# A change to a kernel

A Trainium2 kernel in Tile. Each change is traced through the code before it is run; then its result is given, and at the end why.

## The inputs

From the reference program:

~~~python
kernel_name = 'mk_prb_d2_jaxref_r4_85ad11'
~~~

The reference program's inputs, by name, type and shape:

~~~text
L0_attn_encodings: float32 [8, 1024, 256]
L0_attn_attn_W: float32 [256, 768]
L0_attn_attn_b: float32 [768]
L0_attn_out_W: float32 [256, 256]
L0_attn_out_b: float32 [256]
L0_ffn_router_w: float32 [256, 8]
L0_ffn_router_b: float32 [8]
L0_ffn_expert_w: float32 [8, 256, 256]
L0_ffn_expert_b: float32 [8, 256]
L1_attn_W1: float32 [512, 256]
L1_attn_b1: float32 [512]
L1_attn_W2: float32 [256, 512]
L1_attn_b2: float32 [256]
L1_attn_Wq: float32 [256, 256]
L1_attn_Wk: float32 [256, 256]
L1_attn_Wv: float32 [256, 256]
L1_attn_Wo: float32 [256, 256]
L1_ffn_W_exp: float32 [256, 1024]
L1_ffn_b_exp: float32 [1024]
L1_ffn_up_weights: float32 [10, 512, 2, 2]
L1_ffn_up_bias: float32 [1024]
L1_ffn_down_weights: float32 [10, 512, 2, 2]
L1_ffn_W_con: float32 [1024, 256]
L1_ffn_b_con: float32 [256]
L1_ffn_down_bias: float32 [256]
~~~

## The kernel

This version passes the check below. Parts that the changes do not touch are left out, as marked.

~~~python
import math
from collections import deque
from contextlib import ExitStack
import concourse.bass as bass
import concourse.tile as tile
from concourse import mybir
from concourse._compat import with_exitstack
F32 = mybir.dt.float32
U32 = mybir.dt.uint32
AF = mybir.ActivationFunctionType
ALU = mybir.AluOpType
AX = mybir.AxisListType
NB = 8
NTOK = 1024
D = 256
P = 128
NT = NTOK // P
NH = 16
NE = 8
DH = 1024
NST = 10
LN_EPS = 1e-5
EPS = 1e-6
MASKED = -10000.0
C_ID, C_NEG, C_TRI, C_CLAMP, C_CNT, C_DESC, C_ETA, C_KONE, C_MINE = (
    0, 128, 256, 384, 392, 400, 408, 410, 412,
)
C_UPTO, C_STEP, C_SLOT, C_ROW, C_END = 414, 478, 486, 502, 503
NS = NT + NE - 1
# ... lines 30 to 45 stand in the diff
    def piece(self, lane):
        task = lane[0]
        got = next(task.gen, None)
        self.holder = None
        if got is None:
# ... lines 51 to 58 stand in the diff
        return got
    def release(self):
        while self.holder is not None:
# ... lines 62 to 78 stand in the diff
            self.lent, self.spare = self.spare and self.holder is not None, False
            count += got > 0.0
            spent += got
        return budget - spent
    def rate(self):
        most, cost = 0.0, 0.0
        for task in sorted((t for x in self.lanes for t in x), key=lambda t: t.due):
            cost += max(task.cost, 0.0)
# ... lines 87 to 101 stand in the diff
                return
            self.release()
            moved = 0.0
# ... lines 105 to 111 stand in the diff
                        self.release()
        raise AssertionError(f"{late[0][0].gen} waits for what comes later")
class Ring:
    def __init__(self, n):
        self.n, self.users = n, []
    def has(self, count=1):
# ... lines 118 to 126 stand in the diff
def two_layers(ctx: ExitStack, tc: tile.TileContext, a: dict, out: bass.AP):
    nc = tc.nc
    PE, DVE, ACT, POOL, SP = nc.tensor, nc.vector, nc.scalar, nc.gpsimd, nc.sync
    const = ctx.enter_context(tc.tile_pool(name="const", bufs=1))
    work = ctx.enter_context(tc.tile_pool(name="work", bufs=2))
    small = ctx.enter_context(tc.tile_pool(name="small", bufs=2))
    ps_sc = ctx.enter_context(tc.tile_pool(name="ps_sc", bufs=3, space=bass.MemoryType.PSUM))
    ps_av = ctx.enter_context(tc.tile_pool(name="ps_av", bufs=1, space=bass.MemoryType.PSUM))
    ps_ms = ctx.enter_context(tc.tile_pool(name="ps_ms", bufs=1, space=bass.MemoryType.PSUM))
# ... lines 136 to 142 stand in the diff
        turn[0] += 1
        if alone[0] and turn[0] % 4 or fill.spare:
            return pair_bank(name)[:, 0, :]
        return ps_ms.tile([P, 512], F32, tag="ms", name=name)
    def load(name, shape, src):
        t = const.tile(shape, F32, tag=name, name=name)
# ... lines 149 to 152 left out
    def load_x(b):
        t = work.tile([P, NT, D], F32, tag="x", name=f"x_{b}", bufs=3)
# ... lines 155 to 159 left out
    tri = cst[:, C_TRI : C_TRI + P]
    clamp = cst[:, C_CLAMP : C_CLAMP + NT]
    count = cst[:, C_CNT : C_CNT + NT]
# ... lines 163 to 171 left out
    xs = {0: load_x(0)}
# ... lines 173 to 176 left out
    streamed = Ring(2)
    def stream(name):
        return work.tile([P, 2048], F32, tag="wst", name=name)
    xs[1], xs[2] = load_x(1), load_x(2)
# ... lines 181 to 195 left out
    mixed_d = tc.dram_tile([NS * P, D], F32, name="mixed_d")
    ones = const.tile([P, P], F32, tag="ones", name="ones")
    POOL.memset(ones, 1.0)
    half = const.tile([P, NT], F32, tag="half", name="half")
    POOL.memset(half, 0.5)
    nhalf = const.tile([P, NT], F32, tag="nhalf", name="nhalf")
    POOL.memset(nhalf, -0.5)
    masked = const.tile([P, 1], F32, tag="masked", name="masked")
    POOL.memset(masked, MASKED)
    all_vals = []
    for i in range(2):
        t = const.tile([P, NT, 8, 3, 16], F32, tag=f"vals{i}", name=f"vals{i}")
        POOL.memset(t[:, :, :, 1, :], 1.0)
        all_vals.append(t)
    negmax, negmax_h = [], []
    for par in range(2):
        t = const.tile([P, 4, P], F32, tag=f"negmax{par}", name=f"negmax{par}")
        POOL.memset(t, 0.0)
        negmax.append(t)
        negmax_h.append(t.rearrange("p t (h r) -> p t h r", r=32)[:, :, :, free_row[par]])
    zero = work.tile([P, NS * D // 2], F32, tag="h", name="zero")
    POOL.memset(zero, 0.0)
    slots = sorted_d[:, :].rearrange("(p j) d -> p (j d)", p=P)
    for i in range(2):
        SP.dma_start(slots[:, i * NS * D // 2 : (i + 1) * NS * D // 2], zero)
    downb = small.tile([P, D], F32, tag="bf", name="downb", bufs=3)
    SP.dma_start(downb, a["downb"].partition_broadcast(P))
    POOL.tensor_tensor(conb, conb, downb, ALU.add)
    FULL = 855.0
# ... lines 225 to 228 left out
    def stats(x, t, st, mv):
        DVE.bn_stats(st[:, t, :], x[:, t, :])
        DVE.bn_aggr(mv[:, t, :], st[:, t, :])
    def layernorm(x, xn, n, mv=None):
        if mv is None:
            st, mv = new_stats(n)
# ... lines 235 to 252 stand in the diff
                for i in range(4):
                    PE.transpose(
                        ps[:, i * P : (i + 1) * P], src[:, 4 * h + i, c * P : (c + 1) * P], ident
                    )
                copy = DVE.tensor_copy if c == 0 else ACT.copy
                copy(dst[:, c, h * 512 : (h + 1) * 512], ps)
                yield 4 * MOVE
    def project(ps, w, cols, rhs, h, both=(0, 1)):
        for c in both:
            PE.matmul(
# ... lines 263 to 265 left out
    def both(tag, n):
        return [
            work.tile([P, NTOK], F32, tag=f"{tag}{par}", name=f"{tag}{par}_{n}", bufs=1 + par)
            for par in range(2)
        ]
    class Attention:
# ... lines 272 to 275 left out
        def begin(self, g):
            n = self.n
            self.mm[g] = small.tile([P, NT, 4, 2], F32, tag="mm", name=f"mm_{n}_{g}", bufs=3)
            if self.causal:
                POOL.memset(self.mm[g][:, 0:4, :, 1], -3.0e38)
                self.e[g] = small.tile([P, NT, 4], F32, tag="e", name=f"e_{n}_{g}", bufs=3)
        def first(self, g):
            items = []
            for t in range(NT):
                top = (t + 1) * P if self.causal else NTOK
# ... lines 286 to 290 left out
        def max_step(self, g, t, k, w, pr):
            qT, kT, mm = self.q[g], self.k[g], self.mm[g]
            sc = pair_bank(f"mx_{self.n}_{g}_{t}_{k}_{pr}")
            for j in range(2):
                r = 32 * (2 * pr + j)
                PE.matmul(
# ... lines 297 to 305 left out
        def maxima(self, g, h):
# ... lines 307 to 317 left out
            DVE.tensor_scalar(neg, mx, -1.0, None, ALU.mult)
            ACT.activation(e, mx, AF.Exp, bias=masked, scale=-0.25)
            DVE.tensor_scalar(e, e, 1.0, None, ALU.min)
        def put_max(self, g, h):
            ps = pair_bank(f"nm_{self.n}_{g}_{h}")[:, 0, :]
            for i in range(4):
                PE.transpose(ps[:, i * P : (i + 1) * P], negmax[g % 2][:, i, :], ident)
            q = self.q[g][:, h * 512 : (h + 1) * 512]
            DVE.tensor_tensor(q, ps, q, ALU.add)
        def exp_step(self, g, h, kt, pr):
# ... lines 328 to 330 left out
            for j in range(2):
                r = 32 * (2 * pr + j)
                PE.matmul(
# ... lines 334 to 336 left out
            p = work.tile(
                [P, 2, 512], F32, tag="p", name=f"p_{self.n}_{g}_{h}_{kt}_{pr}", bufs=4
            )
            ACT.activation(p[:, :, c0:], sc[:, :, c0:], AF.Exp, scale=0.25)
            if self.causal and kt >= 4 * h:
                POOL.affine_select(
# ... lines 343 to 348 left out
        def last(self, h):
            return 4 * h + 3 if self.causal else NT - 1
        def weigh(self, g, h, av, kt, p2):
            c0, odd = self.skip(h, kt), g % 2
            for i in range(4):
                PE.matmul(
# ... lines 355 to 359 left out
                    start=(kt == 0), stop=(kt == self.last(h)),
                )
        def norm_out(self, g, h, av):
            u = work.tile([P, 512], F32, tag="u", name=f"u_{self.n}_{g}_{h}", bufs=1)
            ACT.copy(u, av)
            return u
        def norm(self, g, h, u):
            n, odd = self.n, g % 2
            if g == 0:
                self.on[h] = work.tile([P, 4, D], F32, tag="on", name=f"on_{n}_{h}")
            ps = pair_bank(f"ut_{n}_{g}_{h}")[:, 0, :]
            for i in range(4):
                PE.transpose(ps[:, i * P : (i + 1) * P], u[:, i * P : (i + 1) * P], ident)
# ... lines 373 to 379 left out
            if self.causal:
                eh = self.e[g][:, 4 * h : 4 * h + 4, :]
                es = work.tile([P, 4, 4, 16], F32, tag="es", name=f"es_{n}_{g}_{h}", bufs=1)
                POOL.tensor_tensor(
                    es, mine_of(self.later[:, 4 * h : 4 * h + 4, :]),
                    eh.unsqueeze(3).to_broadcast([P, 4, 4, 16]), ALU.mult,
                )
                ec = small.tile([P, 4, 4], F32, tag="ec", name=f"ec_{n}_{g}_{h}")
                POOL.tensor_tensor(
                    ec, eh, count[:, 4 * h : 4 * h + 4].unsqueeze(2).to_broadcast([P, 4, 4]),
                    ALU.mult,
# ... lines 391 to 396 left out
            DVE.tensor_tensor(
                mine_of(self.on[h]), num, rc.unsqueeze(3).to_broadcast([P, 4, 4, 16]), ALU.mult
            )
        def outputs(self, h):
            self.oT = work.tile([P, 2, 512], F32, tag="oT", name=f"oT_{self.n}_{h}", bufs=1)
            for c in range(2):
                ps = bank(f"ot_{self.n}_{h}_{c}")
                for i in range(4):
                    PE.transpose(
                        ps[:, i * P : (i + 1) * P], self.on[h][:, i, c * P : (c + 1) * P], ident
                    )
                copy = DVE.tensor_copy if c == 0 else ACT.copy
                copy(self.oT[:, c, :], ps)
                yield 4 * MOVE
    def add_to_all(x, bias):
# ... lines 412 to 418 stand in the diff
        if bias is None:
            DVE.tensor_copy(dst, src)
        else:
# ... lines 422 to 433 stand in the diff
        yield from layernorm(x, xn, n)
        yield from in_xT0.take()
        xT = work.tile([P, 2, NTOK], F32, tag="xT0", name=f"xT_{n}", bufs=1)
        yield from transposed(xn, xT, n)
        xT0[b] = xT
        xn0[b] = xn, slot
# ... lines 440 to 448 stand in the diff
                PE.matmul(
                    ps[:, : D + NE], xT[:, c, t * P : (t + 1) * P], wvr0[:, c, :],
                    start=(c == 0), stop=(c == 1),
                )
            put_values(att.vals, t, ps, bvr0)
            DVE.tensor_tensor(logits[:, t, :], ps[:, D : D + NE], bvr0[:, D:], ALU.add)
            yield FULL
        shape = [P, NT, NE]
        top = small.tile([P, NT], F32, tag="top", name=f"top_{n}")
        hot = small.tile(shape, F32, tag="hot", name=f"hot_{n}")
        gate = small.tile([P, NT], F32, tag="gate", name=f"gate_{n}")
        DVE.tensor_reduce(top, logits, AX.X, ALU.max)
        top_b = top.unsqueeze(2).to_broadcast(shape)
# ... lines 462 to 479 stand in the diff
        rank = small.tile(shape, F32, tag="rank", name=f"rank_{n}", bufs=1)
        tot = small.tile(shape, F32, tag="tot", name=f"tot_{n}", bufs=1)
        of_e = small.tile([P, 3, NE], F32, tag="of_e", name=f"of_e_{n}", bufs=1)
        num, end, base = of_e[:, 0], of_e[:, 1], of_e[:, 2]
        ps = bank(f"rank_{n}")
        PE.matmul(ps[:, : NT * NE], tri, hot, start=True, stop=True)
        PE.matmul(ps[:, P : P + NT * NE], ones, hot, start=True, stop=True)
        psv = ps[:, : 2 * P].rearrange("p (i f) -> p i f", i=2)[:, :, : NT * NE]
        DVE.tensor_copy(rank, psv[:, 0].rearrange("p (t e) -> p t e", e=NE))
        DVE.tensor_copy(tot, psv[:, 1].rearrange("p (t e) -> p t e", e=NE))
        yield 2 * MOVE
# ... lines 491 to 497 stand in the diff
            sq, tot[:, 0].unsqueeze(2).to_broadcast(square),
            tiles_from.unsqueeze(1).to_broadcast(square), ALU.is_gt,
        )
        DVE.tensor_reduce(num, sq, AX.X, ALU.add)
# ... lines 502 to 508 stand in the diff
        DVE.tensor_tensor(rank, rank, hot, ALU.mult)
        top = small.tile([P, NT], F32, tag="top", name=f"pos_{n}")
# ... lines 511 to 517 stand in the diff
            wide, end.unsqueeze(1).to_broadcast(shape), slot_no.unsqueeze(2).to_broadcast(shape),
            ALU.is_le,
        )
        ex = small.tile([P, NS], F32, tag="ex", name=f"ex_{n}", bufs=1)
        DVE.tensor_reduce(ex, wide, AX.X, ALU.add)
# ... lines 523 to 529 stand in the diff
            POOL.indirect_dma_start(
                sorted_d[:, :], bass.IndirectOffsetOnAxis(ap=slot_of[:, t : t + 1], axis=0),
# ... lines 532 to 538 stand in the diff
    def later0(att):
        n = att.n
        slot = None
        if att.b:
            slot = yield from second.take()
            later = work.tile([P, NT, D], F32, tag="second", name=f"later_{n}", bufs=1)
# ... lines 545 to 565 stand in the diff
        n, xT = att.n, xT0[att.b]
        q, k = both("qT", f"{n}_{c}"), both("kT", f"{n}_{c}")
        for par in range(2):
            att.q[2 * c + par], att.k[2 * c + par] = q[par], k[par]
        for h in range(2):
            cols = slice(h * 512, (h + 1) * 512)
            ps = bank(f"q_{n}_{c}_{h}")
            project(ps, wqk0, c * P, xT, h)
            for par in range(2):
                DVE.tensor_scalar(
                    q[par][:, cols], ps, mine[:, par : par + 1], bqk0[:, 0, c, par : par + 1],
                    ALU.mult, ALU.add,
                )
            yield 2 * FULL
            ps = bank(f"k_{n}_{c}_{h}")
# ... lines 581 to 583 left out
                    k[par][:, cols], ps, AF.Identity, bias=bqk0[:, 1, c, par : par + 1],
                    scale=mine[:, par : par + 1],
                )
            yield 2 * FULL
        if c == 1:
# ... lines 589 to 596 stand in the diff
            if s < NS:
                SP.dma_start(halves[:, s % 2, 3 * D :], sorted_d[s * P : (s + 1) * P, :])
                POOL.indirect_dma_start(
# ... lines 600 to 609 stand in the diff
            ps = bank(f"e_{b}_{s}")
            if s:
                w, tok = halves[:, (s - 1) % 2, : 3 * D], halves[:, (s - 1) % 2, 3 * D :]
                for c in range(2):
                    PE.matmul(
# ... lines 615 to 617 left out
            if s < NS:
                was = work.tile([P, D], F32, tag="gT", name=f"et_{b}_{s}")
                for c in range(2):
                    o = D + c * P
                    PE.transpose(
# ... lines 623 to 625 left out
            if s:
                DVE.tensor_tensor(tok, ps[:, :D], w[:, 2 * D :], ALU.add)
                SP.dma_start(mixed_d[(s - 1) * P : s * P, :], tok)
                fetch(s + 1)
            if s == NS - 1:
# ... lines 631 to 662 stand in the diff
                t = 4 * h + i
                ps = bank(f"y_{n}_{t}")
                for c in range(2):
                    PE.matmul(
                        ps[:, :D], att.oT[:, c, i * P : (i + 1) * P], outw[:, c, :],
                        start=(c == 0), stop=(c == 1),
                    )
                DVE.tensor_tensor(x[:, t, :], ps[:, :D], x[:, t, :], ALU.add)
                stats(x, t, *sums)
                yield FULL
        mean_of[b] = sums[1]
        if att.slot is not None:
            second.free(att.slot)
    def butterfly(w, bias, own, other, stages, n, on):
        def scaled(c, s):
            t = small.tile([P, D], F32, tag="bf", name=f"bf_{n}_{s}_{c}", bufs=3)
            if on is ACT:
                ACT.activation(t, w[:, c, :], AF.Copy, scale=own[:, s, c : c + 1])
            else:
                POOL.tensor_scalar(t, w[:, c, :], own[:, s, c : c + 1], None, ALU.mult)
            return t
        for s in stages:
            partner = None
            if bias is not None:
                partner = small.tile([P, 8], F32, tag="bfb", name=f"bfb_{n}_{s}")
            if s < 7:
                st = 1 << s
                swap = small.tile([P, P], F32, tag=f"swap_{n}", name=f"swap_{n}_{s}", bufs=1)
                to = swap.rearrange("p (b e r) -> p b e r", e=2, r=st)
                of = ident.rearrange("p (b e r) -> p b e r", e=2, r=st)
                for i in range(2):
                    POOL.tensor_copy(to[:, :, i, :], of[:, :, 1 - i, :])
                yield Later(1)
                for c in range(0, 8, 2):
                    ps = bank(f"bf_{n}_{s}_{c}")
                    PE.matmul(ps, swap, w[:, c : c + 2, :], start=True, stop=True)
                    for i in range(2):
                        t = scaled(c + i, s)
                        DVE.scalar_tensor_tensor(
                            w[:, c + i, :], ps[:, i * D : (i + 1) * D],
                            other[:, s, c + i : c + i + 1], t, ALU.mult, ALU.add,
                        )
                    yield FULL
                if bias is not None:
                    ps = bank(f"bfb_{n}_{s}")
                    PE.matmul(ps[:, :8], swap, bias, start=True, stop=True)
                    DVE.tensor_copy(partner, ps[:, :8])
            else:
                st = 1 << (s - 7)
                for c in range(8):
# ... lines 713 to 716 left out
                    DVE.scalar_tensor_tensor(
                        tc_, w[:, d, :], other[:, s, c : c + 1], tc_, ALU.mult, ALU.add
                    )
                    DVE.scalar_tensor_tensor(
                        w[:, d, :], w[:, c, :], other[:, s, d : d + 1], td, ALU.mult, ALU.add
                    )
                    POOL.tensor_copy(w[:, c, :], tc_)
                    yield Later(1)
                if bias is not None:
# ... lines 726 to 729 left out
            if bias is not None:
                DVE.tensor_tensor(partner, partner, other[:, s, :], ALU.mult)
                DVE.tensor_tensor(bias, bias, own[:, s, :], ALU.mult)
                DVE.tensor_tensor(bias, bias, partner, ALU.add)
    def fold_up():
        wx = work.tile([P, 8, D], F32, tag="xT1", name="wx", bufs=1)
        SP.dma_start(wx, chunks(a["wexpt"]))
        yield Later(4)
        yield from butterfly(wx, bexp, coef[:, 0], coef[:, 1], range(NST), "up", POOL)
        DVE.tensor_tensor(bexp, bexp, upb, ALU.add)
        wexp = work.tile([P, 4, 512], F32, tag="gm", name="wexp", bufs=1)
        for dc in range(2):
            for h in range(2):
                ps = bank(f"wx_{dc}_{h}")
                for i in range(4):
                    PE.transpose(
                        ps[:, i * P : (i + 1) * P], wx[:, 4 * h + i, dc * P : (dc + 1) * P], ident
                    )
                ACT.copy(wexp[:, 2 * dc + h], ps)
                yield 4 * MOVE
        SP.dma_start(wexp_d, wexp.rearrange("p c f -> p (c f)"))
        folded.append(0)
    def fold_down():
        wcon = work.tile([P, 8, D], F32, tag="vT", name="wcon", bufs=1)
        SP.dma_start(wcon, chunks(a["wcon"]))
        yield Later(4)
        stages = range(NST - 1, -1, -1)
        yield from butterfly(wcon, None, coef[:, 2], coef[:, 3], stages, "dn", ACT)
        SP.dma_start(wcon_d, wcon.rearrange("p c f -> p (c f)"))
        folded.append(1)
    xT1, vT1, gm1, mean_of = {}, {}, {}, {}
    folded = []
    def root(name, src, n):
        t = small.tile([P, NT], F32, tag=name, name=f"{name}_{n}")
        POOL.tensor_tensor(t, src, half, ALU.pow)
        return t
    def clipped(y, n):
        ss = small.tile([P, NT], F32, tag="ss", name=f"ss_{n}")
        for t in range(NT):
            DVE.tensor_scalar(y[:, t, :], y[:, t, :], 8.0, -8.0, ALU.min, ALU.max)
# ... lines 770 to 786 stand in the diff
        yield from layernorm(x, xn, n, mean_of[b])
        yield from in_xT1.take(1, 2)
        xT = work.tile([P, 2, NTOK], F32, tag="xT1", name=f"xT_{n}", bufs=1)
        yield from transposed(xn, xT, n)
        xT1[b] = xT
        yield from add_to_all(x, conb)
        ss, y0 = yield from clipped(xn, n)
# ... lines 794 to 799 left out
        DVE.tensor_scalar(zz, z, -1.0, None, ALU.add)
        DVE.tensor_scalar(t0, z, 1.0, None, ALU.add)
        DVE.tensor_tensor(zz, zz, t0, ALU.mult)
        zr = root("zr", zz, n)
        DVE.tensor_tensor(t0, d0, d0, ALU.mult)
# ... lines 805 to 823 stand in the diff
        vT1[b] = vT
# ... lines 825 to 830 stand in the diff
                PE.matmul(
                    ps[:, :D], vT[:, c, t * P : (t + 1) * P], wv1[:, c, :],
                    start=(c == 0), stop=(c == 1),
                )
            put_values(att.vals, t, ps)
            yield FULL
# ... lines 837 to 845 stand in the diff
        w2t = w12[:, 1024:].rearrange("p (c f) -> p c f", c=4)
# ... lines 847 to 856 stand in the diff
                ps = bank(f"h1_{n}_{h}_{k}")
                project(ps, w1t, k * P, xT, h, (0,))
                yield Part(FULL)
# ... lines 860 to 865 stand in the diff
                    PE.matmul(
                        ps, w2t[:, m, c * P : (c + 1) * P], hT[:, m, :],
                        start=(m == 0), stop=(m == 3),
                    )
                    if m < 3:
                        yield Part(FULL)
                g = gm[:, c, h * 512 : (h + 1) * 512]
                ACT.activation(g, ps, AF.Tanh, bias=b2[:, c : c + 1])
                DVE.tensor_scalar(g, g, 0.1, eta[:, c : c + 1], ALU.mult, ALU.add)
                yield FULL
        gm1[b] = gm
        streamed.free(slot)
        in_xT1.free(b)
    def project1(att, c):
        n, b = att.n, att.b
        vT, gm = vT1[b], gm1[b]
# ... lines 882 to 884 left out
        for h in range(2):
            cols = slice(h * 512, (h + 1) * 512)
            ps = bank(f"q_{n}_{c}_{h}")
            project(ps, wqk1, c * P, vT, h)
            for par in range(2):
                DVE.scalar_tensor_tensor(
                    q[par][:, cols], ps, mine[:, par : par + 1], gm[:, c, cols],
                    ALU.mult, ALU.mult,
                )
            yield 2 * FULL
            ps = bank(f"k_{n}_{c}_{h}")
# ... lines 896 to 899 left out
                    scale=mine[:, par : par + 1],
                )
            yield 2 * FULL
        if c == 1:
            in_vT.free(b)
# ... lines 905 to 916 stand in the diff
        for h in range(2):
            hT = [
                work.tile([P, 4, 512], F32, tag="h", name=f"f_{b}_{h}_{i}") for i in range(2)
            ]
            was, alone[0] = alone[0], True
            for k in range(8):
                ps = bank(f"f_{b}_{h}_{k}")
                project(ps, wexp, k * P, xT, h)
                ACT.activation(hT[k // 4][:, k % 4, :], ps, AF.Gelu, bias=bexp[:, k : k + 1])
            alone[0] = was
            yield 1.0
            for i in range(4):
                t = 4 * h + i
                ps = bank(f"w_{b}_{t}")
                for k in range(8):
                    PE.matmul(
                        ps[:, :D], hT[k // 4][:, k % 4, i * P : (i + 1) * P], wcon[:, k, :],
                        start=(k == 0), stop=(k == 7),
                    )
                    if k % 2 and k < 7:
                        yield Part(FULL)
# ... lines 938 to 949 stand in the diff
                ps = bank(f"o_{n}_{h}_{i}")
                for c in range(2):
                    PE.matmul(
                        ps[:, :D], att.oT[:, c, i * P : (i + 1) * P], wo1[:, c, :],
                        start=(c == 0), stop=(c == 1),
                    )
                ACT.activation(o[:, 4 * h + i, :], ps[:, :D], AF.Copy, scale=0.1)
                yield FULL
        att.o = o
    def add1(att):
        x, o = xs[att.b], att.o
        _, o0 = yield from clipped(o, att.n)
# ... lines 962 to 965 left out
        first.free(att.slot)
# ... lines 967 to 969 left out
    atts = [
        Attention(f"{'ab'[layer]}{b}", b, layer == 0, all_vals[i % 2])
        for i, (layer, b) in enumerate(order)
    ]
    at = {key: att for key, att in zip(order, atts)}
    groups = [(att, g) for att in atts for g in range(4)]
    starts = [0]
    for att, g in groups:
        starts.append(starts[-1] + sum(att.last(h) + 1 for h in range(2)))
    def store_and_load(b):
        if b >= 0:
            SP.dma_start(out[b].rearrange("(t p) d -> p t d", p=P), xs.pop(b))
        if b + 3 < NB:
            xs[b + 3] = load_x(b + 3)
        yield Later(1)
    def begin_attention(i):
        layer, b = order[i]
        s = starts[4 * i : 4 * i + 5]
        if i == len(atts) - 2:
# ... lines 989 to 999 stand in the diff
            fill.add(1, route0(at[0, 0]), 1, s[1])
            fill.add(1, prepare0(at[0, 1]), 4 * FULL, s[3])
# ... lines 1002 to 1019 stand in the diff
            if b + 1 < NB:
                fill.add(0, prepare1(at[1, b + 1]), 8 * FULL, s[3], 0, 24)
                fill.add(3, metric1(at[1, b + 1]), 32 * FULL, s[4] + 8 if b + 2 < NB else s[3])
            if b + 2 < NB:
                fill.add(1, gates0(at[0, b + 2]), 8 * FULL, s[1] + 4, s[0] + 2, 12)
# ... lines 1025 to 1034 stand in the diff
        def __init__(self, i, h):
            self.i, self.h = i, h
            self.att, self.g = groups[i]
            self.due = 2 * (starts[i] + h * (self.att.last(0) + 1)) - 3
            mine = [x for x in self.att.first(self.g) if x[0] // 4 == h]
            self.items = {pr: deque(x for x in mine if x[3] == pr) for pr in range(2)}
# ... lines 1041 to 1045 left out
    open_to, now = 0, 0
# ... lines 1047 to 1049 left out
    def first_pass(pr):
# ... lines 1051 to 1055 left out
        if not half.left():
            half.att.maxima(half.g, half.h)
            to_put.append((now, halves.popleft()))
    def weigh(att, g, h, kt, pair):
# ... lines 1060 to 1062 left out
        if kt == att.last(h):
            return att, g, h, att.norm_out(g, h, att.av)
        return None
    def quota():
        most, left = 0.0, 0
        for half in halves:
            if half.i >= open_to:
                break
            left += half.left()
            most = max(most, left / max(1, half.due - now))
        return min(2, math.ceil(most))
    def put(until):
        while to_put and to_put[0][0] < until:
            half = to_put.popleft()[1]
            half.att.put_max(half.g, half.h)
    for task in (prepare0(at[0, 0]), gates0(at[0, 0]), later0(at[0, 0]), rows_of(0)):
        for _ in task:
            pass
    open_to = 2
    begin_attention(0)
    while halves[0].i == 0:
# ... lines 1084 to 1086 left out
        put(now)
        now += 1
    put(now + 1)
    alone[0] = False
    now = 0
    held = turned = urgent = None
    for i, (att, g) in enumerate(groups):
        if i and g == 0:
            begin_attention(i // 4)
        if i % 2 and i + 1 < len(groups):
            urgent = rows_of(i + 1)
        for h in range(2):
            while halves and (halves[0].i, halves[0].h) <= (i, h):
                first_pass(1)
# ... lines 1101 to 1106 stand in the diff
                pair = []
                for pr in range(2):
                    pair.append(att.exp_step(g, h, kt, pr))
                    for j in range(quota()):
                        first_pass(1 - pr if j == 0 else pr)
                    if pr == 0 and held is not None:
                        turned = weigh(*held)
                    elif turned is not None:
                        turned[0].norm(*turned[1:])
                        turned = None
                    put(now - 1)
                    if urgent is not None:
                        fill.release()
                        cost = next(urgent, None)
                        if cost is None:
                            urgent, open_to = None, i + 3
                            fill.debt = max(fill.debt, -FULL)
                        else:
                            fill.debt -= cost
                    if urgent is None:
                        fill.advance(pr == 1, 1 - att.skip(h, kt) / 512)
                    now += 1
# ... lines 1129 to 1131 left out
    fill.step += 1000000
    fill.finish_due()
    alone[0] = True
    for task in (finish1(att), add1(att), store_and_load(att.b)):
        for _ in task:
            pass
def _constants(np):
# ... lines 1139 to 1143 left out
    masked = NTOK - 1 - (np.arange(NT)[None, :] * P + p[:, None])
# ... lines 1145 to 1149 left out
    c[:, C_UPTO : C_UPTO + NE * NE] = np.tri(NE).reshape(-1)
# ... lines 1151 to 1158 left out
def _layout(np, i):
    f = lambda name: np.asarray(i[name])
    def pairs(w):
        own, fwd, bwd = (np.zeros((NST, DH), np.float32) for _ in range(3))
        for s in range(NST):
            v = w[s].reshape(-1, 1 << s, 2, 2)
            to = lambda p, q: np.stack([p, q], axis=1).reshape(DH)
            own[s] = to(v[:, :, 0, 0], v[:, :, 1, 1])
            fwd[s] = to(v[:, :, 0, 1], v[:, :, 1, 0])
            bwd[s] = to(v[:, :, 1, 0], v[:, :, 0, 1])
        return own, fwd, bwd
# ... lines 1170 to 1180 left out
    up, upf, _ = pairs(f("L1_ffn_up_weights"))
    dn, _, dnb = pairs(f("L1_ffn_down_weights"))
    arrays = {
        "x": f("L0_attn_encodings"),
        "consts": _constants(np),
        "wqk0": np.concatenate([q0, k0], axis=1),
        "bqk0": bqk,
        "wvr0": np.concatenate([v0, f("L0_ffn_router_w")], axis=1),
        "bvr0": np.concatenate([bv0, f("L0_ffn_router_b")]),
        "ew": np.concatenate(
            [
                f("L0_ffn_expert_w").reshape(NE, 2, P, D).transpose(0, 2, 1, 3).reshape(NE * P, 2 * D),
                np.repeat(f("L0_ffn_expert_b"), P, axis=0),
            ],
            axis=1,
# ... lines 1196 to 1205 left out
        "wqk1": np.concatenate([f("L1_attn_Wq").T, f("L1_attn_Wk").T], axis=1),
# ... lines 1207 to 1212 left out
        "wcon": f("L1_ffn_W_con"),
    }
    return {k: np.ascontiguousarray(v) for k, v in arrays.items()}
def kernel(**inputs):
    import numpy as np
    import concourse.bacc as bacc
    from concourse.bass_utils import run_bass_kernel_spmd
# ... lines 1220 to 1228 left out
    out = nc.dram_tensor("out", (NB, NTOK, D), F32, kind="ExternalOutput").ap()
# ... lines 1230 to 1233 left out
~~~

## The check

Each version is built for the chip and then run in the instruction-level simulator with its race detector on. The run must end, and the outputs must be finite and agree with the reference within bounds. A version can fail by a data race, a semaphore race, a deadlock, NaN or inf, wrong values, a read of memory that it has not written, or a refusal by the build. The simulator fills memory that was never written with NaN and refuses most reads of bytes that still belong to an earlier tile. Tile gives a tile its slot at its first write; tiles of one tag take their slots in the order in which the code first writes them, while other ready work may be reordered; a deadlock over slots is found when the kernel is built. The race detector takes semaphore waits and drains, with what follows from them, as order. Queue order serves between TensorE's matmuls and transposes, except in the row-tile case below; on another engine it does not order a compute instruction's write after an earlier compute instruction's read, whatever the distance. It also counts as data races, when nothing orders them, two engines on one PSUM bank and 32-partition quadrant, reads included; two matmuls from different row tiles of one tiling mode into one bank and quadrant; and two Pool instructions in which different Q7 cores both read or both write the same 16 partitions, the cores being counted from each operand's start partition. A wait on an engine's compute instruction covers its earlier compute instructions. Most reads of SBUF or PSUM bytes last written under another tensor's name are refused, padding included.

## Change 1, to the kernel above

~~~diff
--- before.py
+++ after.py
@@ -30,16 +30,20 @@
 class Later:
     def __init__(self, steps):
         self.steps = steps
+class Rest(Later):
+    pass
 class Part:
     def __init__(self, cost):
         self.cost = cost
 class Task:
     def __init__(self, gen, cost, due, after=0, lead=0):
         self.gen, self.cost, self.due, self.ready = gen, cost, due, after
+        self.light = True
         self.rank = due - lead
 class Fill:
     def __init__(self, lanes, share):
         self.lanes, self.step, self.debt = [deque() for _ in range(lanes)], 0, 0.0
+        self.now = 0.0
         self.share, self.holder, self.spare, self.lent = share, None, False, False
     def add(self, lane, *task):
         self.lanes[lane].append(Task(*task))
@@ -51,8 +55,10 @@
             lane.popleft()
             return 0.0
         if isinstance(got, Later):
-            task.ready = self.step + got.steps
+            task.ready = self.now + got.steps
+            task.light = isinstance(got, Rest)
             return 0.0
+        task.light = False
         if isinstance(got, Part):
             self.holder, got = lane, got.cost
         task.cost -= got
@@ -62,17 +68,19 @@
             self.debt -= self.piece(self.holder)
         self.lent = False
     def spend(self, budget, least):
-        spent, count = 0.0, 0
+        spent, count, got = 0.0, 0, 0.0
         while spent < max(budget, least):
             if self.holder is not None:
+                if count and budget - spent < 400.0:
+                    break
                 spent += self.piece(self.holder)
                 self.lent = self.lent and self.holder is not None
                 count = 1
                 continue
-            ready = [x for x in self.lanes if x and x[0].ready <= self.step]
+            ready = [x for x in self.lanes if x and x[0].ready <= self.now]
             if not ready:
                 return min(budget - spent, 0.0)
-            if count and budget - spent < 400.0:
+            if count and budget - spent < 400.0 or count > 1 and got < 600.0:
                 break
             self.spare = count % 2 == 1
             got = self.piece(min(ready, key=lambda x: x[0].rank))
@@ -87,15 +95,23 @@
             most = max(most, cost / max(1, task.due - self.step))
         return most
     def advance(self, last, size):
+        self.now = self.step + 0.5 * last
+        if self.holder is None:
+            self.idle_engines()
         if last:
-            self.debt += max(self.share * size, self.rate())
+            self.debt = max(self.debt + self.share * size, self.rate())
             self.debt = self.spend(self.debt, 500.0 * (self.debt > -2500.0))
             return
         if self.lent:
             self.release()
         if self.debt > 800.0 and self.holder is not None:
             self.debt = self.spend(self.debt, 0.0)
+    def idle_engines(self):
+        for lane in self.lanes:
+            if lane and lane[0].light and lane[0].ready <= self.now:
+                self.piece(lane)
     def finish_due(self):
+        stuck = 0
         for _ in range(100000):
             late = [x for x in self.lanes if any(t.due <= self.step for t in x)]
             if not late:
@@ -105,7 +121,8 @@
             for x in late:
                 moved += self.piece(x)
                 self.release()
-            if not moved:
+            stuck = 0 if moved else stuck + 1
+            if stuck > 20:
                 for x in self.lanes:
                     if x and x not in late:
                         self.piece(x)
@@ -118,9 +135,15 @@
         return not any(self.users[: max(0, len(self.users) + count - self.n)])
     def take(self, count=1, users=1):
         while not self.has(count):
-            yield Later(1)
+            yield Rest(0.5)
         self.users += [users] * count
         return len(self.users) - count
+    def claim(self):
+        self.users.append(1)
+        return len(self.users) - 1
+    def wait(self, i):
+        while any(self.users[: max(0, i + 1 - self.n)]):
+            yield Rest(0.5)
     def free(self, i):
         self.users[i] -= 1
 @with_exitstack
@@ -136,7 +159,7 @@
     ctx.enter_context(tc.manual_schedule())
     alone = [True]
     turn = [0]
-    fill = Fill(5, 1000.0)
+    fill = Fill(6, 700.0)
     def pair_bank(name):
         return ps_sc.tile([P, 2, 512], F32, tag="sc", name=name)
     def bank(name):
@@ -235,18 +258,19 @@
             for t in range(NT):
                 stats(x, t, st, mv)
                 if t % 2:
-                    yield Later(1)
+                    yield Rest(0.5)
         rs = small.tile([P, NT], F32, tag="rs", name=f"rs_{n}")
         DVE.tensor_scalar_add(rs, mv[:, :, 1], LN_EPS)
         POOL.tensor_tensor(rs, rs, nhalf, ALU.pow)
-        yield Later(1)
+        yield Rest(0.5)
         for t in range(NT):
             DVE.tensor_scalar(
                 xn[:, t, :], x[:, t, :], mv[:, t, 0:1], rs[:, t : t + 1], ALU.subtract, ALU.mult
             )
             if t % 2:
-                yield Later(1 + t // 7)
+                yield Rest(0.5) if t < NT - 1 else Later(2)
     def transposed(src, dst, n):
+        yield Later(0)
         for h in range(2):
             for c in range(2):
                 ps = bank(f"tp_{n}_{h}_{c}")
@@ -412,7 +436,7 @@
         for t in range(NT):
             POOL.tensor_tensor(x[:, t, :], x[:, t, :], bias, ALU.add)
             if t % 2:
-                yield Later(1)
+                yield Rest(0.5)
     def put_values(vals, t, ps, bias=None):
         dst = vals[:, t, :, 0:3:2, :]
         src = ps[:, :D].rearrange("p (q e d) -> p q e d", e=2, d=16)
@@ -422,12 +446,12 @@
             bv = bias[:, :D].rearrange("p (q e d) -> p q e d", e=2, d=16)
             DVE.tensor_tensor(dst, src, bv, ALU.add)
     xT0, xn0, gates_of, route_of = {}, {}, {}, {}
-    first, second, mixed = Ring(1), Ring(1), set()
+    first, second, sent, mixed = Ring(1), Ring(1), set(), set()
     in_xT0, in_xT1, in_vT, in_gm, in_sorted = Ring(1), Ring(1), Ring(1), Ring(1), Ring(1)
     def prepare0(att):
         b, n = att.b, att.n
         while b not in xs:
-            yield Later(1)
+            yield Rest(0.5)
         x = xs[b]
         slot = yield from first.take()
         xn = work.tile([P, NT, D], F32, tag="first", name=f"xn_{n}", bufs=1)
@@ -440,9 +464,10 @@
     def gates0(att):
         b, n = att.b, att.n
         while b not in xT0:
-            yield Later(1)
+            yield Rest(0.5)
         xT = xT0[b]
         logits = small.tile([P, NT, NE], F32, tag="lg", name=f"lg_{n}", bufs=1)
+        yield Later(0)
         for t in range(NT):
             ps = bank(f"v_{n}_{t}")
             for c in range(2):
@@ -462,18 +487,18 @@
         DVE.tensor_tensor(hot, logits, top_b, ALU.is_equal)
         DVE.tensor_tensor(logits, logits, top_b, ALU.subtract)
         ACT.activation(logits, logits, AF.Exp)
-        yield Later(1)
+        yield Rest(0.5)
         DVE.tensor_reduce(gate, logits, AX.X, ALU.add)
         DVE.reciprocal(gate, gate)
         DVE.tensor_tensor(hot, hot, desc.unsqueeze(1).to_broadcast(shape), ALU.mult)
         DVE.tensor_reduce(top, hot, AX.X, ALU.max)
-        yield Later(1)
+        yield Rest(0.5)
         DVE.tensor_tensor(hot, hot, top.unsqueeze(2).to_broadcast(shape), ALU.is_equal)
         gates_of[b] = hot, gate
     def route0(att):
         b, n = att.b, att.n
         while b not in gates_of:
-            yield Later(1)
+            yield Rest(0.5)
         yield Later(1)
         hot, gate = gates_of[b]
         shape = [P, NT, NE]
@@ -491,7 +516,7 @@
         for t in range(NT - 2, -1, -1):
             POOL.tensor_tensor(rank[:, t], rank[:, t], tot[:, t + 1], ALU.add)
             POOL.tensor_tensor(tot[:, t], tot[:, t], tot[:, t + 1], ALU.add)
-        yield Later(1)
+        yield Rest(0.5)
         square = [P, NE, NE]
         sq = work.tile(square, F32, tag="es", name=f"sq_{n}", bufs=1)
         DVE.tensor_tensor(
@@ -502,7 +527,7 @@
         DVE.tensor_tensor(sq, upto, num.unsqueeze(1).to_broadcast(square), ALU.mult)
         DVE.tensor_reduce(end, sq, AX.X, ALU.add)
         DVE.tensor_tensor(base, end, num, ALU.subtract)
-        yield Later(1)
+        yield Rest(0.5)
         DVE.scalar_tensor_tensor(
             rank, base.unsqueeze(1).to_broadcast(shape), float(P), rank, ALU.mult, ALU.add
         )
@@ -511,7 +536,7 @@
         DVE.tensor_reduce(top, rank, AX.X, ALU.add)
         slot_of = small.tile([P, NT], U32, tag="slot", name=f"slot_{n}")
         DVE.tensor_copy(slot_of, top)
-        yield Later(1)
+        yield Rest(0.5)
         shape = [P, NS, NE]
         wide = work.tile(shape, F32, tag="es", name=f"wide_{n}", bufs=1)
         DVE.tensor_tensor(
@@ -523,7 +548,7 @@
         DVE.tensor_scalar(ex, ex, float(NE - 1), float(P), ALU.min, ALU.mult)
         rows = small.tile([P, NS], U32, tag="rows", name=f"rows_{n}")
         DVE.tensor_scalar(rows, ex, row, None, ALU.add)
-        yield Later(1)
+        yield Rest(0.5)
         xn, held = xn0.pop(b)
         yield from in_sorted.take()
         for t in range(NT):
@@ -532,7 +557,7 @@
                 xn[:, t, :], None,
             )
             if t % 2:
-                yield Later(1)
+                yield Rest(0.5)
         first.free(held)
         route_of[b] = slot_of, rows, gate
         yield from add_to_all(xs[b], outb)
@@ -545,21 +570,22 @@
         else:
             later = work.tile([P, NT, D], F32, tag="h", name=f"later_{n}")
         att.slot = slot
-        rest = None
+        yield Later(0)
+        rest = new = None
         for t in range(NT - 1, -1, -1):
-            ps = bank(f"later_{n}_{t}")
             own = att.vals[:, t, :, 0:3:2, :]
-            PE.matmul(ps[:, :D], tri, own, start=True, stop=(rest is None))
-            if rest is not None:
-                PE.matmul(ps[:, :D], ones, rest, start=False, stop=True)
-            ACT.copy(later[:, t, :], ps[:, :D])
             if t:
                 new = small.tile([P, 8, 2, 16], F32, tag="rest", name=f"rest_{n}_{t}")
                 if rest is None:
                     POOL.tensor_copy(new, own)
                 else:
                     POOL.tensor_tensor(new, rest, own, ALU.add)
-                rest = new
+            ps = bank(f"later_{n}_{t}")
+            PE.matmul(ps[:, :D], tri, own, start=True, stop=(rest is None))
+            if rest is not None:
+                PE.matmul(ps[:, :D], ones, rest, start=False, stop=True)
+            ACT.copy(later[:, t, :], ps[:, :D])
+            rest = new
             yield FULL
         att.later = later
     def project0(att, c):
@@ -589,8 +615,8 @@
             in_xT0.free(att.b)
     def experts(b):
         while b not in route_of:
-            yield Later(1)
-        slot_of, rows, gate = route_of[b]
+            yield Rest(0.5)
+        rows = route_of[b][1]
         slot = yield from streamed.take()
         halves = stream(f"ew_{b}").rearrange("p (i f) -> p i f", i=2)
         def fetch(s):
@@ -600,10 +626,9 @@
                     halves[:, s % 2, : 3 * D], None, a["ew"],
                     bass.IndirectOffsetOnAxis(ap=rows[:, s : s + 1], axis=0),
                 )
-        yield Later(1)
         fetch(0)
         fetch(1)
-        yield Later(1)
+        yield Later(2)
         was = None
         for s in range(NS + 1):
             yield Later(2)
@@ -631,32 +656,33 @@
                 in_sorted.free(b)
             yield FULL * (s > 0) + 2 * MOVE * (s < NS)
         streamed.free(slot)
-        slot = yield from streamed.take()
-        back = stream(f"back_{b}").rearrange("p (t d) -> p t d", d=D)
-        yield Later(2)
-        for t in range(NT):
-            POOL.indirect_dma_start(
-                back[:, t], None, mixed_d[:, :],
-                bass.IndirectOffsetOnAxis(ap=slot_of[:, t : t + 1], axis=0),
-            )
-            if t % 2:
-                yield Later(1)
-        yield Later(1)
-        x = xs[b]
-        for t in range(NT):
-            DVE.scalar_tensor_tensor(
-                x[:, t, :], back[:, t], gate[:, t : t + 1], x[:, t, :], ALU.mult, ALU.add
-            )
-            if t % 2:
-                yield Later(1)
-        streamed.free(slot)
+        sent.add(b)
+    def collect(b):
+        while b not in sent:
+            yield Rest(0.5)
+        slot_of, _, gate = route_of[b]
+        x, back = xs[b], {}
+        for t in range(NT + 1):
+            if t < NT:
+                back[t] = work.tile([P, D], F32, tag="gT", name=f"back_{b}_{t}")
+                POOL.indirect_dma_start(
+                    back[t], None, mixed_d[:, :],
+                    bass.IndirectOffsetOnAxis(ap=slot_of[:, t : t + 1], axis=0),
+                )
+            if t:
+                DVE.scalar_tensor_tensor(
+                    x[:, t - 1, :], back.pop(t - 1), gate[:, t - 1 : t], x[:, t - 1, :],
+                    ALU.mult, ALU.add,
+                )
+            yield Rest(2)
         mixed.add(b)
     def finish0(att):
         b, n = att.b, att.n
         x = xs[b]
         while b not in mixed:
-            yield Later(1)
+            yield Rest(0.5)
         sums = new_stats(f"b{b}")
+        yield Later(0)
         for h in range(2):
             yield from att.outputs(h)
             for i in range(4):
@@ -770,17 +796,17 @@
             junk = small.tile([P, D], F32, tag="bf", name=f"junk_{n}_{t}", bufs=3)[:, 1:]
             ACT.activation(junk, y[:, t, 1:], AF.Square, accum_out=ss[:, t : t + 1])
             if t % 2:
-                yield Later(1)
+                yield Rest(0.5)
         y0 = small.tile([P, NT], F32, tag="y0", name=f"y0_{n}")
         DVE.tensor_scalar(y0, ss, 1.0, EPS, ALU.add, ALU.add)
         y0 = root("y0r", y0, n)
-        yield Later(1)
+        yield Rest(0.5)
         return ss, y0
     def prepare1(att):
         b, n = att.b, att.n
         x = xs[b]
         while len(folded) < 2 or b not in mean_of:
-            yield Later(1)
+            yield Rest(0.5)
         ring, tag = (second, "second") if b else (first, "first")
         slot = yield from ring.take()
         xn = work.tile([P, NT, D], F32, tag=tag, name=f"xn_{n}", bufs=1)
@@ -805,19 +831,19 @@
         DVE.tensor_tensor(t0, ss, t0, ALU.subtract)
         DVE.tensor_scalar(t0, t0, EPS, None, ALU.max)
         dn = root("dn", t0, n)
-        yield Later(1)
+        yield Rest(0.5)
         DVE.tensor_tensor(z, z, zr, ALU.add)
         ACT.activation(z, z, AF.Ln)
         DVE.tensor_scalar(dn, dn, EPS, None, ALU.add)
         DVE.reciprocal(dn, dn)
-        yield Later(1)
+        yield Rest(0.5)
         DVE.tensor_scalar(z, z, 1e-3, None, ALU.max)
         DVE.tensor_tensor(z, z, dn, ALU.mult)
         DVE.tensor_copy(xn[:, :, 0], d0)
         for t in range(NT):
             DVE.tensor_scalar(xn[:, t, :], xn[:, t, :], z[:, t : t + 1], None, ALU.mult)
             if t % 2:
-                yield Later(1)
+                yield Rest(0.5)
         yield from in_vT.take(1, 2)
         vT = work.tile([P, 2, NTOK], F32, tag="vT", name=f"vT_{n}", bufs=1)
         yield from transposed(xn, vT, f"v{n}")
@@ -825,6 +851,7 @@
         ring.free(slot)
     def values1(att):
         n, vT = att.n, vT1[att.b]
+        yield Later(0)
         for t in range(NT):
             ps = bank(f"v_{n}_{t}")
             for c in range(2):
@@ -837,9 +864,6 @@
         in_vT.free(att.b)
     def metric1(att):
         b, n = att.b, att.n
-        while b not in xT1:
-            yield Later(1)
-        yield from in_gm.take()
         slot = yield from streamed.take()
         w12 = stream(f"w12_{b}")
         w1t = w12[:, :1024].rearrange("p (c f) -> p c f", c=2)
@@ -847,10 +871,12 @@
         SP.dma_start(w1t, chunks(a["w1t"]))
         SP.dma_start(w2t, chunks(a["w2t"]))
         yield Later(3)
+        while b not in xT1:
+            yield Later(1)
         xT = xT1[b]
         if b == 0:
             DVE.tensor_tensor(b1, b1, w1c, ALU.subtract)
-        gm = work.tile([P, 2, NTOK], F32, tag="gm", name=f"gm_{n}", bufs=1)
+        gm = None
         for h in range(2):
             hT = work.tile([P, 4, 512], F32, tag="h", name=f"hT_{n}_{h}")
             for k in range(4):
@@ -860,6 +886,10 @@
                 project(ps, w1t, k * P, xT, h, (1,))
                 ACT.activation(hT[:, k, :], ps, AF.Tanh, bias=b1[:, k : k + 1])
                 yield FULL
+            if gm is None:
+                yield from in_gm.take()
+                gm = work.tile([P, 2, NTOK], F32, tag="gm", name=f"gm_{n}", bufs=1)
+                yield Later(0)
             for c in range(2):
                 ps = bank(f"g_{n}_{c}_{h}")
                 for m in range(4):
@@ -905,12 +935,15 @@
             in_gm.free(b)
     def butterflies(b):
         while b not in xT1:
-            yield Later(1)
-        slot = yield from streamed.take(2)
-        wexp, wcon = stream(f"wexp_{b}"), stream(f"wcon_{b}")
+            yield Rest(0.5)
+        slot = yield from streamed.take()
+        slot_c = streamed.claim()
+        wexp = stream(f"wexp_{b}")
         SP.dma_start(wexp, wexp_d)
+        wexp = wexp.rearrange("p (c f) -> p c f", c=2)
+        yield from streamed.wait(slot_c)
+        wcon = stream(f"wcon_{b}")
         SP.dma_start(wcon, wcon_d)
-        wexp = wexp.rearrange("p (c f) -> p c f", c=2)
         wcon = wcon.rearrange("p (c f) -> p c f", c=8)
         yield Later(3)
         x, xT = xs[b], xT1[b]
@@ -938,12 +971,13 @@
                 DVE.tensor_tensor(x[:, t, :], ps[:, :D], x[:, t, :], ALU.add)
                 yield FULL
         streamed.free(slot)
-        streamed.free(slot + 1)
+        streamed.free(slot_c)
         in_xT1.free(b)
     def finish1(att):
         b, n = att.b, att.n
         att.slot = yield from first.take()
         o = work.tile([P, NT, D], F32, tag="first", name=f"o_{n}", bufs=1)
+        yield Later(0)
         for h in range(2):
             yield from att.outputs(h)
             for i in range(4):
@@ -989,11 +1023,11 @@
             fill.share /= 2
         if i:
             prev = atts[i - 1]
-            soon = s[0] + (7 if layer else 4)
+            soon = s[0] + (12 if layer else 8)
             if prev.causal:
-                fill.add(0, finish0(prev), 12 * FULL, soon, s[0] + 1)
+                fill.add(0, finish0(prev), 12 * FULL, soon, s[0] + 1, 8)
             else:
-                fill.add(0, finish1(prev), 11 * FULL, soon, s[0] + 1)
+                fill.add(0, finish1(prev), 11 * FULL, soon, s[0] + 1, 8)
                 fill.add(0, add1(prev), 0, s[2])
                 fill.add(0, store_and_load(prev.b), 0, s[2])
         if layer == 0 and b == 0:
@@ -1002,18 +1036,20 @@
             fill.add(1, gates0(at[0, 1]), 8 * FULL, s[4])
             fill.add(1, route0(at[0, 1]), 1, s[4])
             fill.add(1, later0(at[0, 1]), 8 * FULL, s[4])
-            fill.add(2, experts(0), 20 * FULL, s[4])
-            fill.add(2, experts(1), 20 * FULL, starts[9])
+            fill.add(2, experts(0), 20 * FULL, s[4] - 16, 0, 16)
+            fill.add(2, collect(0), 0, s[4])
+            fill.add(2, experts(1), 20 * FULL, starts[9] - 16)
+            fill.add(2, collect(1), 0, starts[9])
             fill.add(4, fold_up(), 30 * FULL, s[4] + 4)
             fill.add(3, fold_down(), 28 * FULL, s[4] + 4)
         elif layer == 0 and b == 1:
             fill.add(0, prepare1(at[1, 0]), 8 * FULL, s[3])
             fill.add(0, values1(at[1, 0]), 8 * FULL, s[4])
             fill.add(3, metric1(at[1, 0]), 32 * FULL, s[3])
-            fill.add(2, butterflies(0), 32 * FULL, starts[10])
+            fill.add(5, butterflies(0), 32 * FULL, starts[10])
         elif layer == 0:
             fill.add(3, values1(at[1, b - 1]), 8 * FULL, s[4])
-            fill.add(2, butterflies(b - 1), 32 * FULL, s[4] + 20)
+            fill.add(5, butterflies(b - 1), 32 * FULL, s[4] + 20)
         else:
             if b == 0:
                 fill.add(1, prepare0(at[0, 2]), 4 * FULL, s[2], s[0] + 2)
@@ -1025,10 +1061,11 @@
                 fill.add(1, route0(at[0, b + 2]), 1, s[2], 0, 20)
                 fill.add(1, later0(at[0, b + 2]), 8 * FULL, s[4])
                 fill.add(2, experts(b + 2), 20 * FULL, s[4] + 16, 0, 48)
+                fill.add(4, collect(b + 2), 0, s[4] + 42)
             if b == NB - 2:
                 fill.add(0, values1(at[1, b + 1]), 8 * FULL, s[4])
             if b == NB - 1:
-                fill.add(2, butterflies(b), 32 * FULL, s[4])
+                fill.add(5, butterflies(b), 32 * FULL, s[4])
         if layer == 0 and 1 < b < NB - 1:
             fill.add(1, prepare0(at[0, b + 1]), 4 * FULL, s[4] + 4, s[2] + 2, 20)
     class Half:
@@ -1101,6 +1138,7 @@
             put(now + 1)
             for kt in range(att.last(h) + 1):
                 fill.step += 1
+                fill.now = fill.step
                 alone[0] = True
                 fill.finish_due()
                 alone[0] = False
~~~

### Trace

1. The diff, in order.
- `Rest`, `Task.light`, `Fill.now`: clock of half steps.
- `spend`, `advance`, `idle_engines`, `finish_due`: when filler pieces run; light pieces run free; a stuck lane waits 20 rounds before the others are pushed.
- `Ring.claim`, `wait`: a slot reserved before it is free.
- Lanes 5 to 6, share 700; many `Later(1)` become `Rest(0.5)`, with `Later(0)` before PE work.
- `later0`: running sum moved ahead of the matmuls.
- `experts` loses its gather; `collect` does it through tag `gT`.
- `metric1`: `streamed` taken before the `xT1` wait; `gm` taken later.
- `butterflies`: second `wst` slot claimed.
- `begin_attention`: `soon` from 7/4 to 12/8; `experts(1)` due `starts[9] - 16`; `collect` tasks added; butterflies to lane 5.

2. `later0`. At t=7 `new` copies `own`, `rest` is None, one matmul with start and stop. At t=6 `new` is the old sum plus `own`, and the matmul still reads the old `rest`. At t=0 `new` is unchanged and `rest` holds the sum of t=1..7. The third `rest` tile follows the last read of the first in code order. Values agree with the old order.

3. `claim`. Butterflies takes index k and claims k+1. Another `take` wants index k+2, so `users[:k+1]` must be zero, which includes wexp. No `wst` tile can be written between wexp and wcon. Closed.

4. Can `metric1(b+1)` hold a `wst` slot, wait for `xT1`, and so block `butterflies(b)`, which must free `in_xT1`? For b≥1, butterflies is added one attention before that metric task, and the earlier holders are due 8 and 16 steps into it, so its two indices come first. For b=0, `experts(1)` is due at 96, the last step before the metric task is added, which leaves a poll of lane 5 in that step if the urgent rows are through. Narrow, but the order is the right one there.

5. Tag `h`. `metric1` may now hold `hT` while it waits for `in_gm`, and butterflies writes two `h` tiles in one piece. Its own batch's butterflies passes `streamed.wait(slot_c)` only after the metric slot is freed. The previous batch's butterflies frees `in_xT1` before `xT1` exists. They do not meet.

6. Tag `gT`, two slots. In `collect`, back[t] is written while back[t-1] lives, and back[t-2] was read on the trip before. Experts keeps one `was` between trips. Lane 2 runs experts(0), collect(0), experts(1), collect(1) in order. Later collects are due at `s[4] + 42`, before the next experts task is added at the end of a 48-step attention. Two users do not overlap. `mixed_d` is a tracked DRAM tile.

7. Now `soon`. `finish0` and `finish1` read `self.on[h]` of the previous attention in `outputs`. `norm` with g == 0 writes a new `work.tile([P, 4, D], F32, tag="on"...)`; `work` has two buffers, both held by the previous attention's on[0] and on[1]. So `outputs(0)` of the old attention must be emitted before the new `norm(0, 0)`.

8. When is that norm? In a non-causal attention h=0 has kt 0..7. The last pair is weighed at the next trip, pr=0, and normed at its pr=1. That is k=8, where `fill.step` is s[0]+9. In a causal one it is s[0]+5. The old dues, s[0]+7 and s[0]+4, forced the finish before it through `finish_due`. The new ones, s[0]+12 and s[0]+8, do not.

9. Does priority replace the force? The lead of 8 gives rank s[0]+4 or s[0]. At a causal start the rate is at least 11·855/7 ≈ 1340 per step, and `outputs(0)` is the first two pieces, so it is probably emitted within four steps. This holds only if `finish0` is not waiting at `while b not in mixed`.

10. Steps: a causal attention has 4·(4+8) = 48, so starts[4]=48, starts[8]=96, starts[9]=112. `finish0` of (0,1), added at 96, waits for `collect(1)`, due only at 112. All other batches have collect forced before the attention's end: batch 0 at 48, later ones at +42.

11. When can `collect(1)` end? `experts(0)` cannot do 16 trips of `Later(2)` between its route and step 32, so it is likely forced at 32; `collect(0)` has nine `Rest(2)` and ends near 48, forced there. `experts(1)` thus starts at about 48. It needs `Later(2)` and then 16 trips each opened by `Later(2)`: about 34 steps, so not before 82 even if never delayed.

12. `collect(1)` then has nine yields of `Rest(2)`, about 16 to 18 steps, so `mixed.add(1)` comes at about 99 to 101 at best. The norm that needs the slot is at 105. Slack is some three or four steps.

13. Is experts(1) delayed? Its rank is 96. `prepare1(0)` and `metric1(0)` rank 84, and the latter has 32 pieces, mostly ready once `xT1` exists. `min(ready, key=...rank)` serves those first. While `urgent` is set in groups 5 and 7, `advance` is not called at all. The experts task will therefore run close to its due, 96; then collect ends near 112. `finish_due` treats `finish0` as late only at 108, after the norm.

14. At step 105 `norm` writes the new `on` tile while both slots belong to att (0,1), whose PE transposes in `outputs` are emitted later. DVE waits there for PE. PE, before those transposes, has score and maxima matmuls, and DVE must still empty the maxima banks, after the blocked write. Neither can advance: a cycle over slots. Lines of `max_step` and of the main loop are left out, but the maxima reduction and `put_max` on DVE feed later PE work in any case.

15. Remaining: `finish_due` with `stuck > 20` still pushes other lanes; `Rest` in the ternary yield parses as intended; `spend` breaking with a holder leaves the same lent state as before, which `advance` releases. No new operand is illegal: the gathers go to SBUF from POOL.

16. Ranking: the `on` slot cycle between att (0,1) and (1,0) is the fault found; its timing rests on unseen costs, but the margin is small and the contention points one way. The forecast is a deadlock over slots, found when the kernel is built.

Verdict before the run: it deadlocks (chance of passing: 35 in 100).

### Result

The version deadlocked.

~~~text
DeadlockException: Deadlock detected!
Tile back_1_6_5613 (needed by I-5616, InstDMACopy from kernel.py::668) is waiting for a slot of tag 'gT' of pool 'work' (bufs=2); all of that tag's slots are held by back_1_4_5456, back_1_5_5561.
Tile on_b0_0_5492 (needed by I-5500, InstTensorTensor from kernel.py::421) is waiting for a slot of tag 'on' of pool 'work' (bufs=2); all of that tag's slots are held by on_a1_0_3430, on_a1_1_3718.
Tile tp_a2_0_0_5567 (needed by I-5568, InstMatmult from kernel.py::278) is waiting for a slot of tag 'ms' of pool 'ps_ms' (bufs=1); all of that tag's slots are held by w_0_3_5461.
If the tiles on a line above must be live at the same time, raise bufs= for their tag or give some of them another tag.
  line 1268, in kernel: with tile.TileContext(nc) as tc:
~~~

## Trying a fix

Steps 7 to 14 found it: on_b0_0 is the write of `norm` at step 105, on_a1_0 and on_a1_1 are the unread tiles of (0,1), and back_1_6 shows `collect(1)` unfinished. Both dues must precede that norm: `soon` by 8 or 4, `collect(1)` at `starts[8]`.

~~~diff
--- before.py
+++ after.py
@@ -1024,5 +1024,5 @@
         if i:
             prev = atts[i - 1]
-            soon = s[0] + (12 if layer else 8)
+            soon = s[0] + (8 if layer else 4)
             if prev.causal:
                 fill.add(0, finish0(prev), 12 * FULL, soon, s[0] + 1, 8)
@@ -1040,5 +1040,5 @@
             fill.add(2, collect(0), 0, s[4])
             fill.add(2, experts(1), 20 * FULL, starts[9] - 16)
-            fill.add(2, collect(1), 0, starts[9])
+            fill.add(2, collect(1), 0, starts[8])
             fill.add(4, fold_up(), 30 * FULL, s[4] + 4)
             fill.add(3, fold_down(), 28 * FULL, s[4] + 4)
~~~

`collect(1)` is now forced, behind `experts(1)`, at step 96, so `finish0` no longer waits for `mixed`. The finish is forced by s[0]+8 or s[0]+4, one step before `norm` at s[0]+9 or s[0]+5. Tile sizes do not change. The gathers come in one run, but each `gT` slot's reader is emitted before its reuse. A later fault over `h`, `wst` or the `first` ring may have been hidden; that keeps the chance moderate. Chance of passing: 66 in 100.

The patched version passed the check.

The run confirms that the two dues together cure the fault; the patched version was not run on a chip. Neither hunk was run alone, so "Both dues must precede that norm" is too strong: the kernel before change 1 forced `finish0` at 103 without an early due for its gather. Given up are four steps of the looser `soon`, which leaves one step of that loosening in a non-causal attention and none in a causal one, and the spread of `collect(1)` past step 96. No later fault showed in the check.

## Why change 1 failed

The rule comes from Tile's slots: the write that reuses an `on` slot waits for the last read of the old tile, so that read must not depend on the write or on work queued behind it. Emitting the read first secures this. A rank only favours that order; a due forces it. Before change 1, `soon` at s[0] + 7 or s[0] + 4 ran `finish_due` on the finish before the first `norm`, and its pushing of other lanes could also carry the gather that sets `mixed`.

On a chip. The build stops while the instructions are being ordered, so no program exists and nothing reaches a chip.

The trace in hindsight. Steps 7, 8, 10 and 13 decided it: two `on` slots, the norm at 105, `finish0` late only at 108, and batch 1's collect due at 112.

Step 12 is false in "Slack is some three or four steps": 105 less its own 99 to 101 leaves four to six. The conclusion survives, because step 13 ranks `experts(1)` at 96 behind 84 for `metric1(0)`.

Step 14 rested on left-out lines when it named the maxima banks. The message shows PE stopped at tag `ms` instead: `tp_a2_0_0` waits for the bank of `w_0_3`, which the add on DVE after its matmuls has to read, and DVE is stopped at the write of `on_b0_0`. Step 13's "near 112" is an estimate: the message shows only that collect was unfinished when the `on` tile was needed. The patched version needs no such estimate, since it forces collect at 96 and the finish by 104.

To carry over. When a change loosens the due of the task that frees a tile's slots, or moves a step it waits for into another task, compare the dues of both tasks with the step at which the tile that needs one of those slots is first written.
